# A change to a kernel

A Trainium2 kernel in raw Bass. Each change is traced through the code before it is run; then its result is given, and at the end why.

## The inputs

From the reference program:

~~~python
kernel_name = 'mk_recurrent_d2_jaxref_r8_7eb036'
~~~

The reference program's inputs, by name, type and shape:

~~~text
L0_attn_x: float32 [32, 256, 128]
L0_attn_Wq: float32 [128, 128]
L0_attn_Wk: float32 [128, 128]
L0_attn_Wv: float32 [128, 128]
L0_attn_Wo: float32 [128, 128]
L0_ffn_centroids: float32 [8, 128]
L0_ffn_ln_g: float32 [8, 128]
L0_ffn_ln_b: float32 [8, 128]
L0_ffn_W1: float32 [8, 128, 512]
L0_ffn_b1: float32 [8, 512]
L0_ffn_W2: float32 [8, 512, 128]
L0_ffn_b2: float32 [8, 128]
L1_attn_w_r: float32 [128, 128]
L1_attn_w_k: float32 [128, 128]
L1_attn_w_v: float32 [128, 128]
L1_attn_w_g: float32 [128, 128]
L1_attn_w_o: float32 [128, 128]
L1_attn_time_maa_k: float32 [128]
L1_attn_time_maa_v: float32 [128]
L1_attn_time_maa_r: float32 [128]
L1_attn_time_maa_g: float32 [128]
L1_attn_time_decay: float32 [16]
L1_attn_time_faaaa: float32 [16]
L1_attn_ln_g: float32 [128]
L1_attn_ln_b: float32 [128]
L1_ffn_gate_w: float32 [128, 8]
L1_ffn_gate_b: float32 [8]
L1_ffn_w1: float32 [8, 128, 512]
L1_ffn_b1: float32 [8, 512]
L1_ffn_w2: float32 [8, 512, 128]
L1_ffn_b2: float32 [8, 128]
~~~

## The kernel

This version passes the check below. Parts that the changes do not touch are left out, as marked.

~~~python
from collections import namedtuple
from contextlib import ExitStack
import concourse.bass as bass
from concourse import mybir
ALU = mybir.AluOpType
ACT = mybir.ActivationFunctionType
F32 = mybir.dt.float32
I32 = mybir.dt.int32
U32 = mybir.dt.uint32
AX = mybir.AxisListType
P = 128
B, L, D = 32, 256, 128
TOK = B * L
NT = TOK // P
GT = 4
G = NT // GT
GW = GT * P
E, F = 8, 512
FC = F // P
HEADS, HN = 16, 8
SLOT = 256
HALVES = SLOT // P
CHOICES = (1, 2)
TILES = tuple((TOK * c // SLOT + E - 1 + 3) // 4 * 4 for c in CHOICES)
MAXT = max(TILES)
THR = TOK // SLOT
LN_EPS = 1e-5
DEN_EPS = 1e-6
GN_EPS = 1e-5 * 64
HUGE = 3.0e38
ENGINES = 5
WB = 4
PARAMS = 16 * 24
CREDIT = 2
WORDS = 11012
C_B1 = (0, E * FC)
C_LNG = 2 * E * FC
C_LNB = C_LNG + E
C_CENT = C_LNB + E
C_MAA = C_CENT + E
C_GNG = C_MAA + 4
C_GNB = C_GNG + 1
class Steps:
    def __init__(self, sem, per=0):
        self.sem, self.per, self.base, self.n = sem, per, 0, 0
    def at(self, i):
        assert self.n in (0, self.per), (self.n, self.per)
        self.base, self.n = i * self.per, 0
    def one(self):
        self.n += 1
        return 1
    def all(self):
        return self.base + self.n
def program(nc, a, out):
    with ExitStack() as ctx:
        def sb(name, shape, dt=F32):
            return ctx.enter_context(nc.sbuf_tensor(name, shape, dt))
        def sem(name):
            return ctx.enter_context(nc.semaphore(name))
        X = sb("X", [P, NT, D])
        XN = sb("XN", [P, NT, D])
        S = sb("S", [P, NT, D])
        XN2 = sb("XN2", [P, NT, D])
        KV = [XN2[:, par * NT // 2:(par + 1) * NT // 2, :].rearrange("p a b -> p (a b)") for par in range(2)]
        TOEP = sb("TOEP", [P, HEADS, 2 * P])
        COLS = sb("COLS", [P, P])
        IDENT = sb("IDENT", [P, P])
        UPPER = sb("UPPER", [P, P])
        ONES = sb("ONES", [P, P])
        BLOCK = sb("BLOCK", [P, P])
        ZERO4 = sb("ZERO4", [P, 1])
        EPSC = sb("EPSC", [P, 3])
        IE8 = sb("IE8", [P, E])
        ITHR = sb("ITHR", [P, THR])
        ITILE = sb("ITILE", [P, MAXT])
        TD = sb("TD", [P, HEADS])
        TU = sb("TU", [P, HEADS])
        LW = sb("LW", [P, HEADS])
        GB = sb("GB", [P, E])
        GWT = sb("GWT", [P, E])
        WA = sb("WA", [P, 4, D])
        WT = sb("WT", [P, 5, D])
        B2 = sb("B2", [P, E, D])
        MX = sb("MX", [P, 2, NT])
        IDX = sb("IDX", [P, NT])
        CNT = sb("CNT", [P, 4, E])
        TE = sb("TE", [P, MAXT], I32)
        TEF = sb("TEF", [P, MAXT])
        POSF = sb("POSF", [P, NT])
        POS = sb("POS", [P, 2, NT], U32)
        WTS = sb("WTS", [P, 3, NT])
        ARENA = sb("ARENA", [P, WORDS])
        def carve():
            at = [0]
            def take(*shape):
                n = 1
                for s in shape:
                    n *= s
                v = ARENA[:, at[0]:at[0] + n]
                at[0] += n
                assert at[0] <= WORDS, at[0]
                if len(shape) == 2:
                    v = v.rearrange("p (a b) -> p a b", a=shape[0])
                if len(shape) == 3:
                    v = v.rearrange("p (a b c) -> p a b c", a=shape[0], b=shape[1])
                return v
            return take
        PS = ctx.enter_context(nc.psum_tensor("PS", [P, 8, 512], F32))
        disp = nc.dram_tensor("disp", (MAXT * SLOT, D), F32, kind="Internal").ap()
        ybuf = nc.dram_tensor("ybuf", (MAXT * SLOT, D), F32, kind="Internal").ap()
# ... lines 111 to 129 left out
        out_done = [sem(f"out_done{i}") for i in range(2)]
        def some(layer, names):
            names = names.split()
            return namedtuple("Sems", names)(*(sem(f"{n}_{layer}") for n in names))
        LNS = [some(la, "ln_steps var_made sd_made xn_made xn_kept xn_turned xt_made logits_made lg_kept")
               for la in range(2)]
        RT = [some(la, "rt_steps onehot_made ranks_made w_exp") for la in range(2)]
        SC = [some(la, "staged sent0 sent1") for la in range(2)]
        FF = [some(la, "w_in0 w_in1 w_in2 w_in3 rows_in0 rows_in1 rows_in2 rows_in3 turned xf_made h_made "
                       "hid_made y_made b2_made par_made y_kept y_out0 y_out1") for la in range(2)]
        CB = [some(la, "pos_staged got0 got1 u_steps u_made silu_made post_steps x_made") for la in range(2)]
        AT = some("a0", "xs_in0 xs_in1 turned xt_made qkv_made ek_made eq_made v_made phi_steps phi_made "
                        "aug_made masked num_made dd_made out_steps out_made s_made s_kept")
        RW = some("a1", "xs_in0 xs_in1 turned xt_made mix_steps mixed kvr_made g_made k_kept v_kept r_kept "
                        "g_kept kv_made chunk_steps prod_made red_made gn_steps sq_in sq_made "
                        "sd_in sd_made yn_made yt_made ya_made yg_made s_made s_kept pad_zeroed")
        def rounds(eng, first, count, body, ways=2):
            with eng.Fori(0, count // ways) as it:
                for u in range(ways):
                    q = (first + u) % ways
                    body(it * ways + (first + u), q, it + (first + u) // ways)
        def hold(eng, s, value):
            eng.wait_ge(s, value)
            eng.sem_inc(passed, 1)
        def barrier(eng, n):
            eng.drain().then_inc(phase_done, 1)
            eng.wait_ge(phase_done, ENGINES * n)
        def grp(arr, g):
            return arr[:, bass.ds(g * GT, GT), :]
        t1 = carve()
        XN_ST = [t1(GT, D) for _ in range(2)]
        XT_ST = [t1(GT, P) for _ in range(2)]
        ST = [t1(GT, 6) for _ in range(2)]
        ST2 = [t1(GT, 6) for _ in range(2)]
        SM = [t1(16, GT) for _ in range(2)]
        ROWS = t1(P)
        WNAT = t1(5, D)
        EXPO = t1(2 * P)
        LG = ARENA[:, WORDS - NT * E:WORDS].rearrange("p (t e) -> p t e", e=E)
        t2 = carve()
        RA, RB, RC, RD = [t2(NT, E) for _ in range(4)]
        RTH = t2(E, THR)
        RTT = t2(MAXT, E)
        RONE = t2(NT)
        OH = [t2(NT, E) for _ in range(2)]
        t3 = carve()
        A_XS = [t3(GT, D) for _ in range(2)]
        A_XT = [t3(GT, P) for _ in range(2)]
        A_E = t3(GT, P)
        A_E2 = t3(GT, P)
        A_KF = [t3(GT, D) for _ in range(2)]
        A_VA = [t3(GT, 2 * D) for _ in range(2)]
        A_QF = [t3(GW) for _ in range(2)]
        A_M = t3(2, 2 * D)
        A_DD = t3(GW)
        A_OT = [t3(GW) for _ in range(2)]
# ... lines 186 to 188 left out
        F_D = [t4(HALVES, D) for _ in range(WB)]
        F_X = [t4(SLOT) for _ in range(2)]
        F_H = [t4(FC, SLOT) for _ in range(2)]
        F_Y = [t4(HALVES, D) for _ in range(2)]
        F_PAR = [t4(FC + 2) for _ in range(2)]
        F_B2 = [t4(D) for _ in range(2)]
        t5 = carve()
        C_Y = [t5(2 * GT, D) for _ in range(2)]
        C_U = [t5(GT, D) for _ in range(2)]
        C_S = [t5(GT, D) for _ in range(2)]
        C_O = [t5(GT, D) for _ in range(2)]
        C_T = t5(GT, D)
        t6 = carve()
        R_XS = [t6(GT, D) for _ in range(2)]
        R_XT = [t6(2, L + 1) for _ in range(2)]
        R_XX = t6(GW)
        R_MIX = t6(4, GW)
        R_K, R_V = [t6(GW) for _ in range(2)]
        R_R = [t6(GW) for _ in range(2)]
        R_G = [t6(GW) for _ in range(2)]
        R_P = t6(1024)
        R_Y = t6(GW)
        R_YC = t6(GW)
        R_SQ = t6(GW)
        R_YN = t6(GT, D)
        R_SM = t6(4, 64)
        STAGE = [sb(f"STAGE{i}", [P, GT, D]) for i in range(2)]
        POS_ST = [sb(f"POS_ST{i}", [P, 2, GT], U32) for i in range(2)]
        def by_buffer(f):
            return (f.rows_in0, f.rows_in1, f.rows_in2, f.rows_in3), (f.w_in0, f.w_in1, f.w_in2, f.w_in3)
        def load_b2(sp, la):
            src = a[f"L{la}_ffn_b2"].rearrange("(o e) d -> o (e d)", o=1).to_broadcast([P, E * D])
            sp.dma_start(B2[:].rearrange("p e d -> p (e d)"), src).then_inc(b2_in, 16)
        def sp_attention_loads(sp, dst, sems, turned):
            def load(g, par, use):
                sp.wait_ge(turned, g + 1)
                sp.dma_start(dst[par], grp(XN, g)).then_inc(sems[par], 16)
            rounds(sp, 0, G, load)
        def sp_experts(sp, la):
            f = FF[la]
            rows_in, w_in = by_buffer(f)
            w1 = a[f"L{la}_ffn_W1" if la == 0 else "L1_ffn_w1"]
            w2 = a[f"L{la}_ffn_W2" if la == 0 else "L1_ffn_w2"]
            def load(t, q, use, first=False):
                e = sp.value_load(TE[0:1, bass.ds(t, 1)], min_val=0, max_val=E - 1)
                if not first:
                    sp.wait_ge(f.turned, t + CREDIT - WB + 1)
                sp.dma_start(F_D[q], disp.rearrange("(t h p) d -> p (t h) d", h=HALVES, p=P)
                             [:, bass.ds(t * HALVES, HALVES), :]).then_inc(rows_in[q], 16)
                if not first:
                    sp.wait_ge(f.h_made, t + CREDIT - WB + 1)
                sp.dma_start(F_W1[q], w1.rearrange("e d f -> d e f")[:, bass.ds(e, 1), :]
                             .rearrange("p e f -> p (e f)")).then_inc(w_in[q], 16)
                if not first:
                    sp.wait_ge(f.y_made, t + CREDIT - WB + 1)
                sp.dma_start(F_W2[q], w2.rearrange("e (c p) d -> p (e c) d", p=P)
                             [:, bass.ds(e * FC, FC), :]).then_inc(w_in[q], 16)
            for t in range(WB):
                load(t, t, 0, True)
            rounds(sp, WB, TILES[la] - WB, load, WB)
        def pool_send(pool, la, src, extra):
            c, s = CHOICES[la], SC[la]
            sent = (s.sent0, s.sent1)
            def send(g, par, use, first=False):
                if extra:
                    extra(g, par, first)
                if not first:
                    hold(pool, sent[par], use * 16 * GT * c)
                pool.tensor_copy(STAGE[par][:], grp(src, g)).then_inc(s.staged, 1)
                pool.tensor_copy(POS_ST[par][:, 0:c, :], POS[:, 0:c, bass.ds(g * GT, GT)]).then_inc(s.staged, 1)
                hold(pool, s.staged, 2 * g + 2)
                for j in range(GT):
                    for i in range(c):
                        pool.indirect_dma_start(
                            out=disp, out_offset=bass.IndirectOffsetOnAxis(ap=POS_ST[par][:, i, j:j + 1], axis=0),
                            in_=STAGE[par][:, j, :], in_offset=None).then_inc(sent[par], 16)
            send(0, 0, 0, True)
            send(1, 1, 0, True)
            rounds(pool, 2, G - 2, send)
            for par in range(2):
                pool.wait_ge(sent[par], G // 2 * 16 * GT * c)
        def pool_store_y(pool, la):
            f = FF[la]
            def store(t, par, use):
                hold(pool, f.y_kept, t + CREDIT + 1)
                pool.dma_start(ybuf.rearrange("(t h p) d -> p (t h) d", h=HALVES, p=P)
                               [:, bass.ds(t * HALVES, HALVES), :], F_Y[par]).then_inc((f.y_out0, f.y_out1)[par], 16)
            rounds(pool, 0, TILES[la], store)
            for s in (f.y_out0, f.y_out1):
                pool.wait_ge(s, 16 * TILES[la] // 2)
# ... lines 279 to 301 left out
            def body(g, par, use):
                pe.wait_ge(s.xn_made, g + 1)
                pe.wait_ge(s.xt_made, g + 1)
                for j in range(GT):
                    last = pe.transpose(PS[:, par, j * P:(j + 1) * P], XN_ST[par][:, j, :], IDENT[:])
                last.then_inc(s.xn_turned, 1)
                pe.wait_ge(s.xt_made, g + CREDIT + 1)
                pe.wait_ge(s.lg_kept, g + 1)
                for j in range(GT):
                    last = pe.matmul(PS[:, 2 + par, j * E:(j + 1) * E], XT_ST[par][:, j, :], router,
                                     start=True, stop=True)
                last.then_inc(s.logits_made, 1)
            rounds(pe, 0, G, body)
        def pe_ranks(pe, la):
            r = RT[la]
            pe.wait_ge(r.onehot_made, 1)
            oh = RA.rearrange("p t e -> p (t e)")
            pe.matmul(PS[:, 4, :], UPPER[:], oh, start=True, stop=True)
            pe.matmul(PS[:, 5, :], ONES[:], oh, start=True, stop=True).then_inc(r.ranks_made, 1)
# ... lines 321 to 324 left out
            def turn(g, par, use):
                pe.wait_ge(xs_in[par], 16 * (use + 1))
                pe.wait_ge(AT.xt_made, g)
                for j in range(GT):
                    last = pe.transpose(PS[:, 0, j * P:(j + 1) * P], A_XS[par][:, j, :], IDENT[:])
                last.then_inc(AT.turned, 1)
            def project(g, par):
                pe.wait_ge(AT.xt_made, g + 1)
                pe.wait_ge(AT.phi_made, g)
                pe.wait_ge(AT.v_made, g)
                for j in range(GT):
                    pe.matmul(PS[:, 2 + j // 2, (j % 2) * 2 * D:(j % 2 + 1) * 2 * D], A_XT[par][:, j, :],
                              WA[:, 1:3, :].rearrange("p a d -> p (a d)"), start=True, stop=True)
                pe.matmul(PS[:, 1, :], WA[:, 0, :], A_XT[par].rearrange("p a b -> p (a b)"),
                          start=True, stop=True).then_inc(AT.qkv_made, 1)
# ... lines 340 to 348 left out
            def apply(g, par):
                pe.wait_ge(AT.masked, g + 1)
                pe.wait_ge(AT.out_made, g)
                for i in range(2):
                    for s in range(2):
                        last = pe.matmul(PS[:, 5 + i, s * L:(s + 1) * L], A_M[:, s, i * D:(i + 1) * D],
                                         A_QF[par][:, s * L:(s + 1) * L], start=True, stop=True)
                last.then_inc(AT.num_made, 1)
            def final(g, par):
                pe.wait_ge(AT.out_made, g + 1)
                pe.wait_ge(AT.s_kept, g)
                for j in range(GT):
                    last = pe.matmul(PS[:, 7, j * D:(j + 1) * D], A_OT[par][:, j * P:(j + 1) * P], WA[:, 3, :],
                                     start=True, stop=True)
                last.then_inc(AT.s_made, 1)
            def body(g, par, use, first=False, final_group=False):
                if not final_group:
                    turn(g + 1, 1 - par, use + par)
                sums(g, par)
                if not final_group:
                    project(g + 1, 1 - par)
                apply(g, par)
                if not first:
                    final(g - 1, 1 - par)
# ... lines 373 to 384 left out
            def turn(t, q, use):
                par = q % 2
                pe.wait_ge(rows_in[q], 16 * (use + 1))
                pe.wait_ge(f.xf_made, t + 1)
                for h in range(HALVES):
                    last = pe.transpose(PS[:, par, h * P:(h + 1) * P], F_D[q][:, h, :], IDENT[:])
                last.then_inc(f.turned, 1)
# ... lines 392 to 409 left out
            def body(t, q, use):
                turn(t + 1, (q + 1) % WB, use + (q + 1) // WB)
                hidden(t, q, use)
                result(t - 1, (q - 1) % WB, use + (q - 1) // WB)
# ... lines 414 to 424 left out
        def pe_recurrence(pe):
            xs_in = (RW.xs_in0, RW.xs_in1)
            pe.sem_inc(RW.turned, CREDIT)
            def turn(g, par, use):
                pe.wait_ge(xs_in[par], 16 * (use + 1))
                pe.wait_ge(RW.g_kept, g)
                for j in range(GT):
                    last = pe.transpose(PS[:, 0, j * P:(j + 1) * P], R_XS[par][:, j, :], IDENT[:])
                last.then_inc(RW.turned, 1)
            def project(g):
                pe.wait_ge(RW.mixed, g + 1)
                for i in range(3):
                    for j in range(GT):
                        last = pe.matmul(PS[:, 1 + i, j * D:(j + 1) * D], R_MIX[:, i, j * P:(j + 1) * P],
                                         WT[:, i, :], start=True, stop=True)
                last.then_inc(RW.kvr_made, 1)
                pe.matmul(PS[:, 0, :], WT[:, 3, :], R_MIX[:, 3, :], start=True, stop=True).then_inc(RW.g_made, 1)
            def chunk(g, par, c):
                if c == 0:
                    pe.wait_ge(RW.kv_made, g + 1)
                pe.wait_ge(RW.prod_made, 4 * g + c + 1)
                for h in range(4):
                    kv = KV[par].rearrange("p (h t q) -> p h t q", t=GT, q=64)[:, 4 * c + h, :, :]
                    ps = PS[:, 4 + 2 * (c % 2) + h // 2, (h % 2) * 256:(h % 2 + 1) * 256]
                    pv = ps.rearrange("p (t q) -> p t q", q=64)
                    pe.matmul(pv, TOEP[:, 4 * c + h, 0:P], kv, start=True, stop=False)
                    last = pe.matmul(pv[:, 1::2, :], TOEP[:, 4 * c + h, P:2 * P], kv[:, 0::2, :],
                                     start=False, stop=True)
                last.then_inc(RW.chunk_steps, 1)
            def turn_back(g):
                pe.wait_ge(RW.yn_made, g + 1)
                for j in range(GT):
                    last = pe.transpose(PS[:, 1, j * P:(j + 1) * P], R_YN[:, j, :], IDENT[:])
                last.then_inc(RW.yt_made, 1)
            def final(g):
                pe.wait_ge(RW.yg_made, g + 1)
                for j in range(GT):
                    last = pe.matmul(PS[:, 2, j * D:(j + 1) * D], R_SQ[:, j * P:(j + 1) * P], WT[:, 4, :],
                                     start=True, stop=True)
                last.then_inc(RW.s_made, 1)
            def body(g, par, use, first=False, final_group=False):
                if not final_group:
                    turn(g + 1, 1 - par, use + par)
                if not first:
                    turn_back(g - 1)
                chunk(g, par, 0)
                if not first:
                    final(g - 1)
                chunk(g, par, 1)
                if not final_group:
                    if not first:
                        pe.wait_ge(RW.s_kept, g)
                    project(g + 1)
                chunk(g, par, 2)
                chunk(g, par, 3)
            turn(0, 0, 0)
            project(0)
            body(0, 0, 0, first=True)
            rounds(pe, 1, G - 2, body)
            body(G - 1, (G - 1) % 2, (G - 1) // 2, final_group=True)
            turn_back(G - 1)
            final(G - 1)
        def act_norm(act, la):
            s = LNS[la]
            norms = 2 if la == 0 else 1
            act.sem_inc(s.xn_kept, CREDIT)
            act.sem_inc(s.xt_made, CREDIT)
            def body(g, par, use):
                for i in range(norms):
                    act.wait_ge(s.var_made, norms * g + i + 1)
                    nc.scalar.activation(SM[par][:, 8 * i + 6, :], SM[par][:, 8 * i + 5, :], ACT.Sqrt
                                         ).then_inc(s.sd_made, 1)
                    if i == 0:
                        hold(act, s.xn_made, g + 1)
                        nc.scalar.activation(grp(XN, g), XN_ST[par], ACT.Copy).then_inc(s.xn_kept, 1)
                act.wait_ge(s.xn_turned, g + CREDIT + 1)
                act.wait_ge(s.logits_made, g + 1)
                nc.scalar.activation(XT_ST[par].rearrange("p a b -> p (a b)"), PS[:, par, :], ACT.Copy
                                     ).then_inc(s.xt_made, 1)
            rounds(act, 0, G, body)
        def act_linear_attention(act):
            def keep_turned(g, par):
                act.wait_ge(AT.turned, g + CREDIT + 1)
                nc.scalar.activation(A_XT[par].rearrange("p a b -> p (a b)"), PS[:, 0, :], ACT.Copy
                                     ).then_inc(AT.xt_made, 1)
            def exps(g, par):
                act.wait_ge(AT.qkv_made, g + 1)
                kv = PS[:, 2:4, :].rearrange("p b (j c d) -> p (b j) c d", c=2, d=D)
                nc.scalar.activation(A_E, kv[:, :, 0, :], ACT.Exp).then_inc(AT.ek_made, 1)
                nc.scalar.activation(A_VA[par][:, :, 0:D], kv[:, :, 1, :], ACT.Copy).then_inc(AT.v_made, 1)
                nc.scalar.activation(A_E2.rearrange("p a b -> p (a b)"), PS[:, 1, :], ACT.Exp
                                     ).then_inc(AT.eq_made, 1)
            def dens(g):
                act.wait_ge(AT.num_made, g + 1)
                act.wait_ge(AT.out_made, g)
                nc.scalar.activation(A_DD, PS[:, 6, :], ACT.Identity, bias=EPSC[:, 1:2]).then_inc(AT.dd_made, 1)
            def keep_s(g):
                hold(act, AT.s_made, g + CREDIT + 1)
                nc.scalar.activation(grp(S, g), PS[:, 7, :].rearrange("p (a d) -> p a d", d=D), ACT.Copy
                                     ).then_inc(AT.s_kept, 1)
            def body(g, par, use, first=False, final_group=False):
                if not final_group:
                    keep_turned(g + 1, 1 - par)
                    exps(g + 1, 1 - par)
                dens(g)
                if not first:
                    keep_s(g - 1)
# ... lines 532 to 540 left out
            def body(t, par, use):
                act.wait_ge(f.h_made, t + CREDIT + 1)
                act.wait_ge(f.par_made, t + 1)
                act.wait_ge(f.y_made, t + 1)
                for c in range(FC):
                    last = nc.scalar.activation(
                        F_H[par][:, c, :], PS[:, 2 + 2 * par + c // 2, (c % 2) * SLOT:(c % 2 + 1) * SLOT],
                        func, bias=F_PAR[par][:, c:c + 1])
                last.then_inc(f.hid_made, 1)
            rounds(act, 0, TILES[la], body)
        def act_combine(act, la):
            b = CB[la]
            def body(g, par, use):
                act.wait_ge(b.u_made, g + 1)
                act.wait_ge(b.x_made, g + 1)
                nc.scalar.activation(C_S[par], C_U[par], ACT.Silu).then_inc(b.silu_made, 1)
            rounds(act, 0, G, body)
        def act_recurrence(act):
            def keep_turned(g, par):
                act.wait_ge(RW.turned, g + CREDIT + 1)
                nc.scalar.activation(R_XT[par][:, :, 1:L + 1], PS[:, 0, :].rearrange("p (s t) -> p s t", s=2),
                                     ACT.Copy).then_inc(RW.xt_made, 1)
            def keep_kvr(g, par):
                act.wait_ge(RW.kvr_made, g + 1)
                act.wait_ge(RW.kv_made, g)
                for ps, dst, s in ((1, R_K, RW.k_kept), (2, R_V, RW.v_kept), (3, R_R[par], RW.r_kept)):
                    nc.scalar.activation(dst.rearrange("p (h t n) -> p t h n", t=GT, n=HN),
                                         PS[:, ps, :].rearrange("p (t h n) -> p t h n", t=GT, n=HN),
                                         ACT.Copy).then_inc(s, 1)
                act.wait_ge(RW.g_made, g + 1)
                nc.scalar.activation(R_G[par], PS[:, 0, :], ACT.Silu).then_inc(RW.g_kept, 1)
            def squares(g):
                act.wait_ge(RW.sq_in, g + 1)
                nc.scalar.activation(R_SQ, R_YC, ACT.Square).then_inc(RW.sq_made, 1)
                act.wait_ge(RW.sd_in, g + 1)
                nc.scalar.activation(R_SM[:, 2, :], R_SM[:, 1, :], ACT.Sqrt, scale=1.0 / HN,
                                     bias=EPSC[:, 2:3]).then_inc(RW.sd_made, 1)
            def affine(g):
                act.wait_ge(RW.yt_made, g + 1)
                nc.scalar.activation(R_XX2, PS[:, 1, :], ACT.Identity, scale=COLS[:, C_GNG:C_GNG + 1],
                                     bias=COLS[:, C_GNB:C_GNB + 1]).then_inc(RW.ya_made, 1)
            def keep_s(g):
                hold(act, RW.s_made, g + 1)
                nc.scalar.activation(grp(S, g), PS[:, 2, :].rearrange("p (a d) -> p a d", d=D), ACT.Copy
                                     ).then_inc(RW.s_kept, 1)
            def body(g, par, use, first=False, final_group=False):
                if not final_group:
                    keep_turned(g + 1, 1 - par)
                if not first:
                    affine(g - 1)
                    keep_s(g - 1)
                if not final_group:
                    keep_kvr(g + 1, 1 - par)
                squares(g)
            keep_turned(0, 0)
            keep_kvr(0, 0)
            body(0, 0, 0, first=True)
            rounds(act, 1, G - 2, body)
            body(G - 1, (G - 1) % 2, (G - 1) // 2, final_group=True)
            affine(G - 1)
            keep_s(G - 1)
        R_XX2 = R_YC
        def dve_norm(v, la):
            s = LNS[la]
            k = Steps(s.ln_steps, 17 if la == 0 else 8)
            v.sem_inc(s.lg_kept, CREDIT)
            def moments(src, st, sm, i):
                for j in range(GT):
                    last = v.bn_stats(st[:, j, :], src(j))
# ... lines 610 to 660 left out
            def body(g, par, use):
                norm(g, par, use)
                logits(g - 1, 1 - par)
# ... lines 664 to 670 left out
            def step(ins):
                ins.then_inc(r.rt_steps, k.one())
                v.wait_ge(r.rt_steps, k.all())
# ... lines 674 to 737 left out
            def mask(g):
                v.wait_ge(AT.aug_made, g + 1)
                v.wait_ge(AT.num_made, g)
                v.tensor_tensor(A_M.rearrange("p s (i d) -> p (s i) d", d=D),
                                PS[:, 4, :].rearrange("p (a d) -> p a d", d=D),
                                BLOCK[:].unsqueeze(1).to_broadcast([P, GT, D]), ALU.mult).then_inc(AT.masked, 1)
            def divide(g, par):
                ko.at(g)
                v.wait_ge(AT.dd_made, g + 1)
                v.reciprocal(A_DD, A_DD).then_inc(AT.out_steps, ko.one())
                v.wait_ge(AT.out_steps, ko.all())
                v.wait_ge(AT.s_made, g + 1)
                v.tensor_tensor(A_OT[par], PS[:, 5, :], A_DD, ALU.mult).then_inc(AT.out_made, 1)
            def body(g, par, use, first=False, final_group=False):
                mask(g)
                if not final_group:
                    phi(g + 1, 1 - par)
                divide(g, par)
# ... lines 756 to 782 left out
            def out_bias(e, t, par):
                hold(v, f.y_kept, t + 1)
                v.tensor_copy(F_B2[par], B2[:, bass.ds(e, 1), :].rearrange("p e d -> p (e d)")
                              ).then_inc(f.b2_made, 1)
# ... lines 787 to 794 left out
            def body(t, par, use, first=False):
                e = inputs(t + 1, 1 - par)
                result(t - 1, 1 - par, use + par - 1, first)
                out_bias(e, t + 1, 1 - par)
# ... lines 799 to 836 left out
            def body(g, par, use):
                total(g, par, use)
                post(g - 1, 1 - par, use + par - 1)
# ... lines 840 to 846 left out
        def dve_recurrence(v):
# ... lines 848 to 854 left out
            def mixes(g, par):
                km.at(g)
                v.wait_ge(RW.xt_made, g + 1)
                v.wait_ge(RW.g_made, g)
                now, before = R_XT[par][:, :, 1:L + 1], R_XT[par][:, :, 0:L]
                xx = R_XX.rearrange("p (s t) -> p s t", s=2)
                v.tensor_tensor(xx, before, now, ALU.subtract).then_inc(RW.mix_steps, km.one())
                v.wait_ge(RW.mix_steps, km.all())
                for i in range(4):
                    last = v.scalar_tensor_tensor(out=R_MIX[:, i, :].rearrange("p (s t) -> p s t", s=2), in0=xx,
                                                  scalar=COLS[:, C_MAA + i:C_MAA + i + 1], in1=now,
                                                  op0=ALU.mult, op1=ALU.add)
                last.then_inc(RW.mixed, 1)
            def chunk(g, par, c):
                v.wait_ge(RW.chunk_steps, 4 * g + c + 1)
                if c == 0:
                    v.wait_ge(RW.r_kept, g + 1)
                prod = R_P.rearrange("p (a n m) -> p a n m", n=HN, m=HN)
                ps = PS[:, 4 + 2 * (c % 2):6 + 2 * (c % 2), :].rearrange("p b (a n m) -> p (b a) n m", n=HN, m=HN)
                r = R_R[par][:, c * P:(c + 1) * P].rearrange("p (a n) -> p a n", n=HN)
                v.tensor_tensor(prod, ps, r.unsqueeze(3).to_broadcast([P, HEADS, HN, HN]), ALU.mult
                                ).then_inc(RW.prod_made, 1)
                v.wait_ge(RW.prod_made, 4 * g + c + 1 + CREDIT)
                v.tensor_reduce(R_Y[:, c * P:(c + 1) * P].rearrange("p (a m) -> p a m", m=HN),
                                R_P.rearrange("p (a n m) -> p a m n", n=HN, m=HN), AX.X, ALU.add
                                ).then_inc(RW.red_made, 1)
                v.wait_ge(RW.red_made, 4 * g + c + 1)
            def group_norm(g):
                kc.at(g)
                y = R_Y.rearrange("p (a m) -> p a m", m=HN)
                yc = R_YC.rearrange("p (a m) -> p a m", m=HN)
                sq = R_SQ.rearrange("p (a m) -> p a m", m=HN)
                v.tensor_reduce(R_SM[:, 0, :], y, AX.X, ALU.add).then_inc(RW.gn_steps, kc.one())
                v.wait_ge(RW.gn_steps, kc.all())
                v.scalar_tensor_tensor(out=yc, in0=R_SM[:, 0, :].unsqueeze(2).to_broadcast([P, 64, HN]),
                                       scalar=-1.0 / HN, in1=y, op0=ALU.mult, op1=ALU.add).then_inc(RW.sq_in, 1)
                v.wait_ge(RW.sq_made, g + 1)
                v.tensor_reduce(R_SM[:, 1, :], sq, AX.X, ALU.add).then_inc(RW.sd_in, 1)
                v.wait_ge(RW.sd_made, g + 1)
                v.reciprocal(R_SM[:, 3, :], R_SM[:, 2, :]).then_inc(RW.gn_steps, kc.one())
                v.wait_ge(RW.gn_steps, kc.all())
                v.tensor_tensor(R_YN.rearrange("p t (h m) -> p h t m", m=HN),
                                R_YC.rearrange("p (h t m) -> p h t m", t=GT, m=HN),
                                R_SM[:, 3, :].rearrange("p (h t) -> p h t", t=GT).unsqueeze(3)
                                .to_broadcast([P, HEADS, GT, HN]), ALU.mult).then_inc(RW.yn_made, 1)
            def gate(g, par):
                v.wait_ge(RW.ya_made, g + 1)
                v.wait_ge(RW.g_kept, g + 1)
                v.tensor_tensor(R_SQ, R_YC, R_G[par], ALU.mult).then_inc(RW.yg_made, 1)
            def body(g, par, use, first=False, final_group=False):
                if not first:
                    gate(g - 1, 1 - par)
                chunk(g, par, 0)
                if not final_group:
                    mixes(g + 1, 1 - par)
                for c in range(1, 4):
                    chunk(g, par, c)
                if not first:
                    v.wait_ge(RW.s_made, g)
                group_norm(g)
            mixes(0, 0)
            body(0, 0, 0, first=True)
            rounds(v, 1, G - 2, body)
            body(G - 1, (G - 1) % 2, (G - 1) // 2, final_group=True)
            gate(G - 1, (G - 1) % 2)
        block = ctx.enter_context(nc.Block())
        @block.sync
        def _(sp):
# ... lines 923 to 942 left out
            def load_x(g, par, use):
                sp.wait_ge(x_in[par], 16 * use)
                sp.dma_start(grp(X, g), x_dram[:, bass.ds(g * GT, GT), :]).then_inc(x_in[par], 16)
            for g in range(2):
                sp.dma_start(grp(X, g), x_dram[:, g * GT:(g + 1) * GT, :]).then_inc(x_in[g], 16)
            rounds(sp, 2, G - 2, load_x)
            sp.wait_ge(s_zeroed, 1)
            fill = disp.rearrange("(c p r) d -> c p (r d)", p=P, r=16)
            for c in range(MAXT * SLOT // (P * 16)):
                sp.dma_start(fill[c], S[:, 0:16, :].rearrange("p a d -> p (a d)")).then_inc(zero_filled, 16)
            barrier(sp, 1)
            barrier(sp, 2)
            sp_attention_loads(sp, A_XS, (AT.xs_in0, AT.xs_in1), AT.turned)
            barrier(sp, 3)
            sp_experts(sp, 0)
            barrier(sp, 4)
            load_b2(sp, 1)
            barrier(sp, 5)
            barrier(sp, 6)
            barrier(sp, 7)
            sp_attention_loads(sp, R_XS, (RW.xs_in0, RW.xs_in1), RW.turned)
            barrier(sp, 8)
            sp_experts(sp, 1)
            barrier(sp, 9)
            def store(g, par, use):
                sp.wait_ge(CB[1].x_made, g + CREDIT + 1)
                sp.dma_start(out_dram[:, bass.ds(g * GT, GT), :], C_O[par]).then_inc(out_done[par], 16)
            rounds(sp, 0, G, store)
            for par in range(2):
                sp.wait_ge(out_done[par], 16 * G // 2)
        @block.gpsimd
        def _(pool):
            k = Steps(pool_steps)
            def made(ins):
                ins.then_inc(pool_steps, k.one())
                pool.wait_ge(pool_steps, k.all())
# ... lines 979 to 1006 left out
            barrier(pool, 1)
            barrier(pool, 2)
            pool.wait_ge(zero_filled, 16 * (MAXT * SLOT // (P * 16)))
            pool_send(pool, 0, XN2, None)
            barrier(pool, 3)
            pool_store_y(pool, 0)
            barrier(pool, 4)
# ... lines 1014 to 1017 left out
            def kv_products(g, par, first):
                hold(pool, RW.v_kept, g + 1)
                if not first:
                    hold(pool, RW.chunk_steps, 4 * g - 4)
                pool.tensor_tensor(
                    KV[par].rearrange("p (a n m) -> p a n m", n=HN, m=HN),
                    R_K.rearrange("p (a n) -> p a n", n=HN).unsqueeze(3).to_broadcast([P, 64, HN, HN]),
                    R_V.rearrange("p (a m) -> p a m", m=HN).unsqueeze(2).to_broadcast([P, 64, HN, HN]),
                    ALU.mult).then_inc(RW.kv_made, 1)
            pool_send(pool, 1, XN, kv_products)
            barrier(pool, 8)
            pool_store_y(pool, 1)
            barrier(pool, 9)
# ... lines 1031 to 1115 left out
_INS = ['L0_attn_x', 'L0_attn_Wq', 'L0_attn_Wk', 'L0_attn_Wv', 'L0_attn_Wo', 'L0_ffn_centroids', 'L0_ffn_ln_g',
# ... lines 1117 to 1120 left out
def kernel(**inputs):
# ... lines 1122 to 1127 left out
    for name in _INS:
        arr = _np.ascontiguousarray(inputs[name])
        arrays[f"in_{name}"] = arr
        args[name] = nc.dram_tensor(f"in_{name}", arr.shape, _mybir.dt.from_np(arr.dtype), kind="ExternalInput").ap()
    out = nc.dram_tensor("out_0", (B, L, D), _mybir.dt.float32, kind="ExternalOutput").ap()
# ... lines 1133 to 1136 left out
~~~

## The check

Each version is built for the chip and then run in the instruction-level simulator with its race detector on. The run must end, and the outputs must be finite and agree with the reference within bounds. A version can fail by a data race, a semaphore race, a deadlock, NaN or inf, wrong values, a read of memory that it has not written, or a refusal by the build. The simulator fills memory that was never written with NaN and refuses most reads of bytes that still belong to an earlier tile.

## Change 1, to the kernel above

~~~diff
--- before.py
+++ after.py
@@ -134,13 +134,13 @@
         LNS = [some(la, "ln_steps var_made sd_made xn_made xn_kept xn_turned xt_made logits_made lg_kept")
                for la in range(2)]
         RT = [some(la, "rt_steps onehot_made ranks_made w_exp") for la in range(2)]
-        SC = [some(la, "staged sent0 sent1") for la in range(2)]
+        SC = [some(la, "staged0 staged1 slots_staged sent0 sent1") for la in range(2)]
         FF = [some(la, "w_in0 w_in1 w_in2 w_in3 rows_in0 rows_in1 rows_in2 rows_in3 turned xf_made h_made "
                        "hid_made y_made b2_made par_made y_kept y_out0 y_out1") for la in range(2)]
         CB = [some(la, "pos_staged got0 got1 u_steps u_made silu_made post_steps x_made") for la in range(2)]
         AT = some("a0", "xs_in0 xs_in1 turned xt_made qkv_made ek_made eq_made v_made phi_steps phi_made "
                         "aug_made masked num_made dd_made out_steps out_made s_made s_kept")
-        RW = some("a1", "xs_in0 xs_in1 turned xt_made mix_steps mixed kvr_made g_made k_kept v_kept r_kept "
+        RW = some("a1", "xs_in0 xs_in1 turned xt_made mix_steps mixed kv_proj r_proj g_made k_kept v_kept r_kept "
                         "g_kept kv_made chunk_steps prod_made red_made gn_steps sq_in sq_made "
                         "sd_in sd_made yn_made yt_made ya_made yg_made s_made s_kept pad_zeroed")
         def rounds(eng, first, count, body, ways=2):
@@ -201,16 +201,18 @@
         t6 = carve()
         R_XS = [t6(GT, D) for _ in range(2)]
         R_XT = [t6(2, L + 1) for _ in range(2)]
-        R_XX = t6(GW)
         R_MIX = t6(4, GW)
         R_K, R_V = [t6(GW) for _ in range(2)]
         R_R = [t6(GW) for _ in range(2)]
         R_G = [t6(GW) for _ in range(2)]
         R_P = t6(1024)
-        R_Y = t6(GW)
+        R_Y = [t6(GW) for _ in range(2)]
         R_YC = t6(GW)
         R_SQ = t6(GW)
         R_YN = t6(GT, D)
+        R_XX = R_YN.rearrange("p a b -> p (a b)")
+        R_YA = R_YC
+        R_YG = R_SQ
         R_SM = t6(4, 64)
         STAGE = [sb(f"STAGE{i}", [P, GT, D]) for i in range(2)]
         POS_ST = [sb(f"POS_ST{i}", [P, 2, GT], U32) for i in range(2)]
@@ -219,11 +221,27 @@
         def load_b2(sp, la):
             src = a[f"L{la}_ffn_b2"].rearrange("(o e) d -> o (e d)", o=1).to_broadcast([P, E * D])
             sp.dma_start(B2[:].rearrange("p e d -> p (e d)"), src).then_inc(b2_in, 16)
-        def sp_attention_loads(sp, dst, sems, turned):
-            def load(g, par, use):
-                sp.wait_ge(turned, g + 1)
-                sp.dma_start(dst[par], grp(XN, g)).then_inc(sems[par], 16)
-            rounds(sp, 0, G, load)
+        def sp_attention_loads(sp, la, dst, sems, turned, src, ahead):
+            sc = SC[la]
+            n = 16 * GT * CHOICES[la]
+            def load(i, par, use):
+                hold(sp, turned, i + 1)
+                sp.dma_start(dst[par], grp(XN, i)).then_inc(sems[par], 16)
+            def stage(g, par, use, first=False):
+                if not first:
+                    hold(sp, (sc.sent0, sc.sent1)[par], n * use)
+                sp.dma_start(STAGE[par][:], grp(src, g)).then_inc((sc.staged0, sc.staged1)[par], 16)
+            def both(g, par, use):
+                load(g + ahead, (par + ahead) % 2, use)
+                stage(g, par, use)
+            for i in range(ahead):
+                load(i, i % 2, 0)
+            for g in range(2):
+                load(g + ahead, (g + ahead) % 2, 0)
+                stage(g, g, 0, True)
+            rounds(sp, 2, G - 2 - ahead, both)
+            for g in range(G - ahead, G):
+                stage(g, g % 2, g // 2)
         def sp_experts(sp, la):
             f = FF[la]
             rows_in, w_in = by_buffer(f)
@@ -246,7 +264,7 @@
             for t in range(WB):
                 load(t, t, 0, True)
             rounds(sp, WB, TILES[la] - WB, load, WB)
-        def pool_send(pool, la, src, extra):
+        def pool_send(pool, la, extra):
             c, s = CHOICES[la], SC[la]
             sent = (s.sent0, s.sent1)
             def send(g, par, use, first=False):
@@ -254,9 +272,9 @@
                     extra(g, par, first)
                 if not first:
                     hold(pool, sent[par], use * 16 * GT * c)
-                pool.tensor_copy(STAGE[par][:], grp(src, g)).then_inc(s.staged, 1)
-                pool.tensor_copy(POS_ST[par][:, 0:c, :], POS[:, 0:c, bass.ds(g * GT, GT)]).then_inc(s.staged, 1)
-                hold(pool, s.staged, 2 * g + 2)
+                pool.tensor_copy(POS_ST[par][:, 0:c, :], POS[:, 0:c, bass.ds(g * GT, GT)]).then_inc(s.slots_staged, 1)
+                hold(pool, s.slots_staged, g + 1)
+                hold(pool, (s.staged0, s.staged1)[par], 16 * (use + 1))
                 for j in range(GT):
                     for i in range(c):
                         pool.indirect_dma_start(
@@ -427,17 +445,26 @@
             pe.sem_inc(RW.turned, CREDIT)
             def turn(g, par, use):
                 pe.wait_ge(xs_in[par], 16 * (use + 1))
-                pe.wait_ge(RW.g_kept, g)
+                pe.wait_ge(RW.xt_made, g)
+                if not (isinstance(g, int) and g < 2):
+                    pe.wait_ge(RW.g_kept, g - 1)
                 for j in range(GT):
                     last = pe.transpose(PS[:, 0, j * P:(j + 1) * P], R_XS[par][:, j, :], IDENT[:])
                 last.then_inc(RW.turned, 1)
-            def project(g):
+            def project_kvr(g, first=False):
                 pe.wait_ge(RW.mixed, g + 1)
+                if not first:
+                    pe.wait_ge(RW.ya_made, g - 2)
+                    pe.wait_ge(RW.s_kept, g - 2)
                 for i in range(3):
                     for j in range(GT):
                         last = pe.matmul(PS[:, 1 + i, j * D:(j + 1) * D], R_MIX[:, i, j * P:(j + 1) * P],
                                          WT[:, i, :], start=True, stop=True)
-                last.then_inc(RW.kvr_made, 1)
+                    if i == 1:
+                        last.then_inc(RW.kv_proj, 1)
+                last.then_inc(RW.r_proj, 1)
+            def project_g(g):
+                pe.wait_ge(RW.xt_made, g + 2 if not isinstance(g, int) or g + 2 <= G else G)
                 pe.matmul(PS[:, 0, :], WT[:, 3, :], R_MIX[:, 3, :], start=True, stop=True).then_inc(RW.g_made, 1)
             def chunk(g, par, c):
                 if c == 0:
@@ -453,37 +480,45 @@
                 last.then_inc(RW.chunk_steps, 1)
             def turn_back(g):
                 pe.wait_ge(RW.yn_made, g + 1)
+                pe.wait_ge(RW.k_kept, g + 1)
                 for j in range(GT):
                     last = pe.transpose(PS[:, 1, j * P:(j + 1) * P], R_YN[:, j, :], IDENT[:])
                 last.then_inc(RW.yt_made, 1)
             def final(g):
                 pe.wait_ge(RW.yg_made, g + 1)
                 for j in range(GT):
-                    last = pe.matmul(PS[:, 2, j * D:(j + 1) * D], R_SQ[:, j * P:(j + 1) * P], WT[:, 4, :],
+                    last = pe.matmul(PS[:, 2, j * D:(j + 1) * D], R_YG[:, j * P:(j + 1) * P], WT[:, 4, :],
                                      start=True, stop=True)
                 last.then_inc(RW.s_made, 1)
-            def body(g, par, use, first=False, final_group=False):
-                if not final_group:
-                    turn(g + 1, 1 - par, use + par)
-                if not first:
+            def body(g, par, use, has=(1, 1, 1, 1)):
+                chunk(g, par, 0)
+                if has[0]:
+                    final(g - 2)
+                chunk(g, par, 1)
+                if has[2]:
+                    project_kvr(g + 1, not has[0])
+                chunk(g, par, 2)
+                if has[3]:
+                    turn(g + 2, par, use + 1)
+                chunk(g, par, 3)
+                if has[1]:
                     turn_back(g - 1)
-                chunk(g, par, 0)
-                if not first:
-                    final(g - 1)
-                chunk(g, par, 1)
-                if not final_group:
-                    if not first:
-                        pe.wait_ge(RW.s_kept, g)
-                    project(g + 1)
-                chunk(g, par, 2)
-                chunk(g, par, 3)
+                if has[2]:
+                    project_g(g + 1)
             turn(0, 0, 0)
-            project(0)
-            body(0, 0, 0, first=True)
-            rounds(pe, 1, G - 2, body)
-            body(G - 1, (G - 1) % 2, (G - 1) // 2, final_group=True)
+            turn(1, 1, 0)
+            project_kvr(0, True)
+            project_g(0)
+            all_groups(pe, body)
             turn_back(G - 1)
+            final(G - 2)
             final(G - 1)
+        def all_groups(eng, body):
+            body(0, 0, 0, (0, 0, 1, 1))
+            body(1, 1, 0, (0, 1, 1, 1))
+            rounds(eng, 2, G - 4, body)
+            body(G - 2, (G - 2) % 2, (G - 2) // 2, (1, 1, 1, 0))
+            body(G - 1, (G - 1) % 2, (G - 1) // 2, (1, 1, 0, 0))
         def act_norm(act, la):
             s = LNS[la]
             norms = 2 if la == 0 else 1
@@ -561,45 +596,60 @@
                 nc.scalar.activation(R_XT[par][:, :, 1:L + 1], PS[:, 0, :].rearrange("p (s t) -> p s t", s=2),
                                      ACT.Copy).then_inc(RW.xt_made, 1)
             def keep_kvr(g, par):
-                act.wait_ge(RW.kvr_made, g + 1)
+                act.wait_ge(RW.kv_proj, g + 1)
                 act.wait_ge(RW.kv_made, g)
                 for ps, dst, s in ((1, R_K, RW.k_kept), (2, R_V, RW.v_kept), (3, R_R[par], RW.r_kept)):
+                    if ps == 3:
+                        act.wait_ge(RW.r_proj, g + 1)
                     nc.scalar.activation(dst.rearrange("p (h t n) -> p t h n", t=GT, n=HN),
                                          PS[:, ps, :].rearrange("p (t h n) -> p t h n", t=GT, n=HN),
                                          ACT.Copy).then_inc(s, 1)
+            def gates(g, par, first=False):
                 act.wait_ge(RW.g_made, g + 1)
+                if not first:
+                    act.wait_ge(RW.yg_made, g - 1)
                 nc.scalar.activation(R_G[par], PS[:, 0, :], ACT.Silu).then_inc(RW.g_kept, 1)
             def squares(g):
                 act.wait_ge(RW.sq_in, g + 1)
+                act.wait_ge(RW.s_made, g)
                 nc.scalar.activation(R_SQ, R_YC, ACT.Square).then_inc(RW.sq_made, 1)
+            def roots(g):
                 act.wait_ge(RW.sd_in, g + 1)
                 nc.scalar.activation(R_SM[:, 2, :], R_SM[:, 1, :], ACT.Sqrt, scale=1.0 / HN,
                                      bias=EPSC[:, 2:3]).then_inc(RW.sd_made, 1)
             def affine(g):
                 act.wait_ge(RW.yt_made, g + 1)
-                nc.scalar.activation(R_XX2, PS[:, 1, :], ACT.Identity, scale=COLS[:, C_GNG:C_GNG + 1],
+                nc.scalar.activation(R_YA, PS[:, 1, :], ACT.Identity, scale=COLS[:, C_GNG:C_GNG + 1],
                                      bias=COLS[:, C_GNB:C_GNB + 1]).then_inc(RW.ya_made, 1)
             def keep_s(g):
                 hold(act, RW.s_made, g + 1)
                 nc.scalar.activation(grp(S, g), PS[:, 2, :].rearrange("p (a d) -> p a d", d=D), ACT.Copy
                                      ).then_inc(RW.s_kept, 1)
-            def body(g, par, use, first=False, final_group=False):
-                if not final_group:
-                    keep_turned(g + 1, 1 - par)
-                if not first:
+            def body(g, par, use, has=(1, 1, 1, 1)):
+                if has[0]:
+                    keep_s(g - 2)
+                if has[1]:
+                    squares(g - 1)
+                if has[2]:
+                    keep_kvr(g + 1, 1 - par)
+                if has[1]:
+                    roots(g - 1)
+                if has[3]:
+                    keep_turned(g + 2, par)
+                if has[1]:
                     affine(g - 1)
-                    keep_s(g - 1)
-                if not final_group:
-                    keep_kvr(g + 1, 1 - par)
-                squares(g)
+                if has[2]:
+                    gates(g + 1, 1 - par, not has[1])
             keep_turned(0, 0)
+            keep_turned(1, 1)
             keep_kvr(0, 0)
-            body(0, 0, 0, first=True)
-            rounds(act, 1, G - 2, body)
-            body(G - 1, (G - 1) % 2, (G - 1) // 2, final_group=True)
+            gates(0, 0, True)
+            all_groups(act, body)
+            keep_s(G - 2)
+            squares(G - 1)
+            roots(G - 1)
             affine(G - 1)
             keep_s(G - 1)
-        R_XX2 = R_YC
         def dve_norm(v, la):
             s = LNS[la]
             k = Steps(s.ln_steps, 17 if la == 0 else 8)
@@ -875,21 +925,24 @@
                 v.tensor_tensor(prod, ps, r.unsqueeze(3).to_broadcast([P, HEADS, HN, HN]), ALU.mult
                                 ).then_inc(RW.prod_made, 1)
                 v.wait_ge(RW.prod_made, 4 * g + c + 1 + CREDIT)
-                v.tensor_reduce(R_Y[:, c * P:(c + 1) * P].rearrange("p (a m) -> p a m", m=HN),
+                v.tensor_reduce(R_Y[par][:, c * P:(c + 1) * P].rearrange("p (a m) -> p a m", m=HN),
                                 R_P.rearrange("p (a n m) -> p a m n", n=HN, m=HN), AX.X, ALU.add
                                 ).then_inc(RW.red_made, 1)
                 v.wait_ge(RW.red_made, 4 * g + c + 1)
-            def group_norm(g):
+            def center(g, par):
                 kc.at(g)
-                y = R_Y.rearrange("p (a m) -> p a m", m=HN)
-                yc = R_YC.rearrange("p (a m) -> p a m", m=HN)
-                sq = R_SQ.rearrange("p (a m) -> p a m", m=HN)
+                v.wait_ge(RW.yg_made, g)
+                y = R_Y[par].rearrange("p (a m) -> p a m", m=HN)
                 v.tensor_reduce(R_SM[:, 0, :], y, AX.X, ALU.add).then_inc(RW.gn_steps, kc.one())
                 v.wait_ge(RW.gn_steps, kc.all())
-                v.scalar_tensor_tensor(out=yc, in0=R_SM[:, 0, :].unsqueeze(2).to_broadcast([P, 64, HN]),
+                v.scalar_tensor_tensor(out=R_YC.rearrange("p (a m) -> p a m", m=HN),
+                                       in0=R_SM[:, 0, :].unsqueeze(2).to_broadcast([P, 64, HN]),
                                        scalar=-1.0 / HN, in1=y, op0=ALU.mult, op1=ALU.add).then_inc(RW.sq_in, 1)
+            def sum_squares(g):
                 v.wait_ge(RW.sq_made, g + 1)
-                v.tensor_reduce(R_SM[:, 1, :], sq, AX.X, ALU.add).then_inc(RW.sd_in, 1)
+                v.tensor_reduce(R_SM[:, 1, :], R_SQ.rearrange("p (a m) -> p a m", m=HN), AX.X, ALU.add
+                                ).then_inc(RW.sd_in, 1)
+            def normalize(g):
                 v.wait_ge(RW.sd_made, g + 1)
                 v.reciprocal(R_SM[:, 3, :], R_SM[:, 2, :]).then_inc(RW.gn_steps, kc.one())
                 v.wait_ge(RW.gn_steps, kc.all())
@@ -900,22 +953,27 @@
             def gate(g, par):
                 v.wait_ge(RW.ya_made, g + 1)
                 v.wait_ge(RW.g_kept, g + 1)
-                v.tensor_tensor(R_SQ, R_YC, R_G[par], ALU.mult).then_inc(RW.yg_made, 1)
-            def body(g, par, use, first=False, final_group=False):
-                if not first:
+                v.tensor_tensor(R_YG, R_YA, R_G[par], ALU.mult).then_inc(RW.yg_made, 1)
+            def body(g, par, use, has=(1, 1, 1, 1)):
+                if has[2]:
+                    mixes(g + 1, 1 - par)
+                chunk(g, par, 0)
+                if has[1]:
+                    center(g - 1, 1 - par)
+                chunk(g, par, 1)
+                if has[1]:
+                    sum_squares(g - 1)
+                chunk(g, par, 2)
+                if has[1]:
+                    normalize(g - 1)
+                chunk(g, par, 3)
+                if has[1]:
                     gate(g - 1, 1 - par)
-                chunk(g, par, 0)
-                if not final_group:
-                    mixes(g + 1, 1 - par)
-                for c in range(1, 4):
-                    chunk(g, par, c)
-                if not first:
-                    v.wait_ge(RW.s_made, g)
-                group_norm(g)
             mixes(0, 0)
-            body(0, 0, 0, first=True)
-            rounds(v, 1, G - 2, body)
-            body(G - 1, (G - 1) % 2, (G - 1) // 2, final_group=True)
+            all_groups(v, body)
+            center(G - 1, (G - 1) % 2)
+            sum_squares(G - 1)
+            normalize(G - 1)
             gate(G - 1, (G - 1) % 2)
         block = ctx.enter_context(nc.Block())
         @block.sync
@@ -952,7 +1010,7 @@
                 sp.dma_start(fill[c], S[:, 0:16, :].rearrange("p a d -> p (a d)")).then_inc(zero_filled, 16)
             barrier(sp, 1)
             barrier(sp, 2)
-            sp_attention_loads(sp, A_XS, (AT.xs_in0, AT.xs_in1), AT.turned)
+            sp_attention_loads(sp, 0, A_XS, (AT.xs_in0, AT.xs_in1), AT.turned, XN2, 0)
             barrier(sp, 3)
             sp_experts(sp, 0)
             barrier(sp, 4)
@@ -960,7 +1018,7 @@
             barrier(sp, 5)
             barrier(sp, 6)
             barrier(sp, 7)
-            sp_attention_loads(sp, R_XS, (RW.xs_in0, RW.xs_in1), RW.turned)
+            sp_attention_loads(sp, 1, R_XS, (RW.xs_in0, RW.xs_in1), RW.turned, XN, 2)
             barrier(sp, 8)
             sp_experts(sp, 1)
             barrier(sp, 9)
@@ -1007,7 +1065,7 @@
             barrier(pool, 1)
             barrier(pool, 2)
             pool.wait_ge(zero_filled, 16 * (MAXT * SLOT // (P * 16)))
-            pool_send(pool, 0, XN2, None)
+            pool_send(pool, 0, None)
             barrier(pool, 3)
             pool_store_y(pool, 0)
             barrier(pool, 4)
@@ -1024,7 +1082,7 @@
                     R_K.rearrange("p (a n) -> p a n", n=HN).unsqueeze(3).to_broadcast([P, 64, HN, HN]),
                     R_V.rearrange("p (a m) -> p a m", m=HN).unsqueeze(2).to_broadcast([P, 64, HN, HN]),
                     ALU.mult).then_inc(RW.kv_made, 1)
-            pool_send(pool, 1, XN, kv_products)
+            pool_send(pool, 1, kv_products)
             barrier(pool, 8)
             pool_store_y(pool, 1)
             barrier(pool, 9)
~~~

### Trace

1. Hunks in order.
 - Semaphores: `staged` becomes `staged0 staged1 slots_staged`; `kvr_made` becomes `kv_proj r_proj`.
 - Arena: `R_XX` now aliases `R_YN`, `R_Y` is doubled, `R_YA = R_YC`, `R_YG = R_SQ`.
 - `sp_attention_loads`: SP now also fills `STAGE`; `pool_send` loses its data copy.
 - `pe_recurrence`: `project` is split, turns run two groups ahead, `final` lags by two, new tail.
 - `all_groups`: two peeled heads, `rounds(eng, 2, 12)`, two peeled tails.
 - `act_recurrence`: `gates` and `roots` are split out, `keep_s` lags by two, new tail.
 - `dve_recurrence`: `center`, `sum_squares`, `normalize` and `gate` are interleaved with the chunks.
 - Call sites follow.

2. Arena space, with `t6` in words: XS 1024, XT 1028, MIX 2048, K and V 1024, R 1024, G 1024, P 1024, Y 1024, YC 512, SQ 512, YN 512, SM 256. The sum is 11012, equal to `WORDS`, so the assert holds.

3. SP staging with G=16. For la=0, ahead=0: loads and stages 0 and 1, then 2..15. For la=1, ahead=2: loads 0 and 1, then load 2/stage 0, load 3/stage 1, the loop loads 4..15 and stages 2..13, then stages 14 and 15 with use 7. Is `STAGE[par]` overwritten while sends read it? `hold(sp, sent[par], n * use)` demands all earlier sends of that parity. Pool waits `16 * (use + 1)` on `staged` before sending, so two increments of one parity never overlap. `POS_ST` keeps its own `sent` hold and `slots_staged >= g + 1`. This closes.

4. Could SP stall the ring? Load g+2 waits `turned >= g+3`, which with the credit of 2 is turn(g), done in PE body g-2. Stage g follows, then Pool's send g, and only then kv_products(g+1), needed by body g+1. No cycle.

5. Bank 0. `turn(g+2)` in body g waits `xt_made >= g+2` and `g_kept >= g+1`, so the last Silu read is over. `project_g(g+1)` waits `xt_made >= g+3`. At g=14 it waits 16 and no turn precedes it. Has gates(14) finished? turn_back(13) before it needs yn_made 14, hence sd_made 14, and roots(13) follows gates(14) on ScalarE, whose queue the Trainium skill's PSUM page calls strict FIFO. Closed.

6. Bank 1. `turn_back(g-1)` waits only `k_kept >= g`, while K(g+1) is in the bank. yn_made >= g needs roots(g-1), issued after keep_kvr(g+1) on ScalarE. Closed. `project_kvr(g+1)` waits `ya_made >= g-1`, covering affine(g-2).

7. Bank 2. `final(g-2)` waits yg_made >= g-1, hence affine(g-2), which follows keep_kvr(g). `project_kvr(g+1)` waits s_kept >= g-1. Both match.

8. Bank 3 at the head. In body 0, `project_kvr(1, True)` waits only `mixed >= 2`. mixes(1) needs xt_made 2 and g_made 1, neither of which follows the read of R(0). chunk(0,0) needs kv_made 1, which rests on v_kept 1, ahead of the R copy. The `prod_made` values 1 and 2 are met by the credit that DVE's `+ CREDIT` wait implies. No printed line orders ScalarE's read of bank 3 for group 0 before PE's write for group 1. In time the long Pool product lies between, so this is a possible race. From group 1 on, xt_made 3 (keep_turned(2) after keep_kvr(1)) or ya_made covers it.

9. SBUF aliases. mixes(g+1) overwrites YN(g-2) after gate(g-2), which waited ya_made and so turn_back. center(g-1) waits yg_made >= g-1, as written. squares(g-1) waits s_made >= g-1, so final(g-2) has read `R_YG`. `R_G[1-par]` is guarded by yg_made. `R_XT[par]` is guarded through mixed >= g+2. `kc` takes one step in center and one in normalize, with no `at` between. These close.

10. Steady trip, g=5. PE: chunk 20, final(3), chunk 21, project_kvr(6), chunk 22, turn(7), chunk 23, turn_back(4), project_g(6). ScalarE: keep_s(3), squares(4), keep_kvr(6), roots(4), keep_turned(7), affine(4), gates(6). DVE: mixes(6), chunk, center(4), chunk, sum_squares(4), chunk, normalize(4), chunk, gate(4). squares(4) needs s_made 4, supplied by final(3) earlier in PE's body. Progress holds.

11. The tail. Bodies 2..15 run finals 0..13, so `s_made` is 14 after `all_groups`. `pe_recurrence` is printed whole and credits only `turned`. `keep_s` waits `s_made, g + 1`, without CREDIT. Remaining on PE:
 `turn_back(G - 1)`, then `final(G - 2)`, then `final(G - 1)`.
 turn_back(15) waits `yn_made >= 16`.

12. Who supplies yn_made 16? DVE's `normalize(15)`, after `sum_squares(15)`, which waits `sq_made >= 16`. That comes from ScalarE's `squares(15)`. The ScalarE tail is `keep_s(G - 2)`, `squares(G - 1)`, and so on.

13. keep_s(14) holds on `s_made >= 15`, and squares(15) itself also waits `s_made >= 15`. The fifteenth increment is final(14), queued on PE behind turn_back(15). Could some other increment fill it? The only printed increment of `RW.s_made` is in `final`, and a credit would let keep_s read bank 2 before its matmul.

14. The ring is therefore PE turn_back(15) → yn_made 16 → DVE sum_squares(15) → sq_made 16 → ScalarE keep_s(14)/squares(15) → s_made 15 → PE final(14), behind turn_back(15). gate(14), which final(14) needs, ran in DVE body 15, so only PE's order blocks it. Barrier 8 is never reached by these engines.

15. Ranking: the tail cycle occurs on every schedule. The bank 3 hole at group 0 is earlier but depends on how strictly the detector treats an interval that is wide in practice. Forecast: the run stops in the recurrence tail with PE, ScalarE and DVE waiting on one another.

Verdict before the run: it deadlocks (chance of passing: 3 in 100).

### Result

The version failed with a data race.

~~~text
PsumBankConflict: PSUM bank conflict (core 0): PE WRITE(PS) and the earlier Activation READ(PS) both use PSUM bank 3, partitions 0-31, and nothing orders them: the earlier instruction is Activation instruction #413 and engine PE is only synchronized with Activation instructions through #412.
Prior Instruction I-3139 : ACT Activation wait:S[r_proj_a1]>=1 out=[dt.float32@ARENA_set+5124:[[11012, 128], [8, 4], [32, 16], [1, 8]]] in=[dt.float32@PS_set+1536:[[4096, 128], [1, 512]], 0, 1, 0] func=ActivationFunctionType.Copy  update:S[r_kept_a1]++1
Current Instruction I-2126 :  PE Matmult out=[dt.float32@PS_set+1536:[[4096, 128], [1, 128]]] in=[dt.float32@WT_set+256:[[640, 128], [1, 128]], dt.float32@ARENA_set+3076:[[11012, 128], [1, 128]]] start_tensor_calc=True stop_tensor_calc=True tile_size=(128, 128) tile_position=(0, 0) 
~~~

## Trying a fix

Step 8 found this: I-2126 is the first matmul of `project_kvr(1, True)` into bank 3, and I-3139, Activation #413, is the group 0 R copy, whose `r_kept` PE never awaits; `v_kept` through `kv_made` reaches only #412. Steps 11 to 14 found a second fault, `final(G - 2)` behind `turn_back(G - 1)`, mended too.

~~~diff
--- before.py
+++ after.py
@@ -454,4 +454,5 @@
             def project_kvr(g, first=False):
                 pe.wait_ge(RW.mixed, g + 1)
+                pe.wait_ge(RW.r_kept, g)
                 if not first:
                     pe.wait_ge(RW.ya_made, g - 2)
@@ -511,6 +512,6 @@
             project_g(0)
             all_groups(pe, body)
+            final(G - 2)
             turn_back(G - 1)
-            final(G - 2)
             final(G - 1)
         def all_groups(eng, body):
~~~

`r_kept >= g` means that R(g-1) has left bank 3 before projection g; its supplier `keep_kvr(g-1)` never needs that projection, so no ring forms. In the tail, `final(14)` needs only `gate(14)` from DVE body 15, and `ya_made` 15 places it after `keep_s(13)` in bank 2. `final(15)` follows `keep_s(14)` through `affine(15)`. No space changes. What remains is a hidden fault in the new SP staging or the lines left out. Chance of passing: 86 in 100.

The patched version passed the check.

The patched version passed, so the race is gone and the tail ends; it was not run on a chip. The patch cures both faults, though no run tested either hunk alone. It gives up no part of the change: from group 2 on the `r_kept` wait repeats an order that `xt_made` already supplies, and `turn_back(15)` depends on `final(14)` anyway. A wait for `r_kept` 1 ahead of DVE's `mixes(1, 1)` would also order the pair.

## Why change 1 failed

Two engines' accesses to one PSUM bank on the same group of 32 partitions need a chain of waits between them, in the peeled trips too; the message shows that the check asks for this.

In the passing kernel `turn(1)` in body 0 waited `g_kept >= 1`, and that Silu follows the R copy. DVE also ran `chunk(0, 0, 0)`, which waits `r_kept >= 1`, before `mixes(1, 1)`. The change lost both chains. The Trainium skill's PSUM page says that an actual overlap raises a collision error and that the colliding reads mostly return wrong data; whether a chip would overlap here was not run.

For the tail the rule is that an in-order queue must not hold a supplier behind an instruction that depends on it.

The trace in hindsight. Step 15 ranked wrongly. Step 8 had found the exact pair and the missing order, then called it "a possible race" because "the long Pool product lies between". That assumed the detector looks at distance in time. A missing chain of waits is enough in any schedule, and body 0 comes long before the tail, so this fault was met first.

The deadlock of steps 11 to 14 is sound on the printed code, but no run showed it: the race stopped the first run earlier, and the patched version has both hunks. The arena sum of step 2 holds, as does step 8's statement that later groups are covered.

To carry over. When a software pipeline is deepened and a wait is dropped or hoisted for its first groups, check each PSUM bank's last reader against its next writer in the peeled trips by waits and queue order alone. A pair with no chain counts as certain for the race detector, and it outranks a deadlock later in the run.
